# A change to a kernel

A Trainium2 kernel in raw Bass. Each change is traced through the code before it is run; then its result is given, and at the end why.

## The inputs

From the reference program:

~~~python
kernel_name = 'mk_flamingo_gated_d1_seqx_r4_e6f380'
~~~

The reference program's inputs, by name, type and shape:

~~~text
x: float32 [8, 512, 256]
ctx_1024: float32 [8, 512, 256]
g_xattn: float32 [1]
g_ffn: float32 [1]
L0_xattn_igate_w: float32 [8, 768]
L0_xattn_igate_b: float32 [8]
L0_xattn_fgate_w: float32 [8, 768]
L0_xattn_fgate_b: float32 [8]
L0_xattn_ln_scale: float32 [256]
L0_ffn_w1: float32 [8, 704, 256]
L0_ffn_w2: float32 [8, 256, 704]
L0_ffn_w3: float32 [8, 704, 256]
L0_ffn_new_w1: float32 [1, 704, 256]
L0_ffn_new_w2: float32 [1, 256, 704]
L0_ffn_new_w3: float32 [1, 704, 256]
L0_ffn_gate_weight: float32 [8, 256]
L0_ffn_new_gate_weight: float32 [1, 256]
L0_ffn_gate_bias: float32 [1]
~~~

## The kernel

This version passes the check below. Parts that the changes do not touch are left out, as marked.

~~~python
from contextlib import ExitStack
import concourse.bass as bass
from concourse import mybir
ALU = mybir.AluOpType
ACT = mybir.ActivationFunctionType
AX = mybir.AxisListType
F32 = mybir.dt.float32
BF16 = mybir.dt.bfloat16
I32 = mybir.dt.int32
U32 = mybir.dt.uint32
P = 128
NB, S, D, NH = 8, 512, 256, 8
DH = D // NH
DV = DH + 1
NC = S // P
NT = NB * NC
BH = NB * NH
TOK = NB * S
NE, HID, TOPK = 9, 704, 2
KD = D // P
HG = 4
NM = 6
HREM = HID - 5 * P
W13 = KD * 2 * HID
W2C = NM * D
WE = W13 + W2C
WALL = NE * WE
WCH = WALL // NT
SLOT = 256
FULL, HALF = 32, 8
GRP = FULL // HALF + 1
# ... lines 32 to 38 stand in the diff
SCALE = float(1.0 / DH ** 0.5)
NEG = -1e30
def build(nc, x, kv, wgate, fib, lnrow, gsc, wroute, rbias, wts, out):
    with ExitStack() as ctx:
        def sb(name, shape, dt=F32):
            return ctx.enter_context(nc.sbuf_tensor(name, shape, dt))
        def sem(name):
            return ctx.enter_context(nc.semaphore(name))
        def dram(name, shape, dt):
            return nc.dram_tensor(name, shape, dt, kind="Internal").ap()
        e_d = dram("e_d", [BH, S], F32); dec_d = dram("dec_d", [BH, NC], F32)
        a_d = dram("a_d", [2 * NB, 3, HG, S], BF16); m_d = dram("m_d", [2 * NB, HG, 3, S], BF16)
        w_d = dram("w_d", [P, 2, WALL], BF16)
        y_d = dram("y_d", [TOK, YW], F32)
        bank = ctx.enter_context(nc.psum_tensor("bank", [P, 8, 512], F32))
        rowj = sb("rowj", [P, P]); rowjb = sb("rowjb", [P, P], BF16); pairj = sb("pairj", [P, HALF]); pcol = sb("pcol", [P, 1]); blk = sb("blk", [P, HG * DV])
        tokp1 = sb("tokp1", [P, NT])
        identf = sb("identf", [P, P]); identb = sb("identb", [P, P], BF16)
        upperb = sb("upperb", [P, P], BF16); onesb = sb("onesb", [P, P], BF16)
        maskb = sb("maskb", [P, P], BF16); sel12 = sb("sel12", [12, HG])
        selt = sb("selt", [12, HG]); blkm = sb("blkm", [P, HG * DV]); blkt = sb("blkt", [P, HG * DV])
        eps_c = sb("eps_c", [P, 1]); neps_c = sb("neps_c", [P, 1]); revj = sb("revj", [P, NE]); one_c = sb("one_c", [P, 1])
        ones_row = sb("ones_row", [P, S])
        wg = sb("wg", [P, 6, 2 * NH]); wwin = sb("wwin", [P, 4, 3 * BH]); fib_s = sb("fib_s", [1, P])
        lnr = sb("lnr", [P, D]); gs = sb("gs", [P, 2]); tg = sb("tg", [P, 2]); lsg = sb("lsg", [P, D])
        wr = sb("wr", [P, KD, NE]); rb = sb("rb", [P, NE])
        col = sb("col", [P, NT, 2 * NH]); dec = sb("dec", [P, NB, 2, NC])
# ... lines 66 to 73 left out
        qT = attn("qT", [P, NB, NC, D]); kT = attn("kT", [P, NB, NC, D])
        vb = [attn(f"vb{w}", [P, NC, NH * DV]) for w in range(2)]; qE = [attn(f"qE{w}", [P, D]) for w in range(2)]
        asb = [attn(f"asb{w}", [24, 2, S], BF16) for w in range(2)]; mx = [attn(f"mx{w}", [24, 2, HG, S], BF16) for w in range(2)]
        vp = [attn(f"vp{w}", [P, 2, NH, DV], BF16) for w in range(2)]
# ... lines 78 to 80 left out
        wst = [attn(f"wst{w}", [P, WCH]) for w in range(2)]
        whl = [attn(f"whl{w}", [P, 2, WCH], BF16) for w in range(2)]
# ... lines 83 to 89 left out
        ap = [late(f"ap{k}", [BH, S], BF16) for k in range(3)]
        mp = [late(f"mp{k}", [BH, S], BF16) for k in range(3)]
        gE = late("gE", [BH, S]); gd = late("gd", [BH, NC]); gdx = late("gdx", [BH, NC])
# ... lines 93 to 96 left out
        xa = [early(f"xa{n}", [P, NC, D]) for n in range(NB)]
# ... lines 98 to 100 left out
        gw = early("gw", [BH, S]); gn = early("gn", [BH, S])
        g1 = early("g1", [BH, S]); g2 = early("g2", [BH, S]); g3 = early("g3", [BH, S])
        ga = early("ga", [BH, S]); gm = early("gm", [BH, S]); lf = early("lf", [BH, S]); cs = early("cs", [BH, S])
        r1 = early("r1", [BH, S]); r2 = early("r2", [BH, S])
# ... lines 105 to 108 left out
        a_x = [sem(f"a_x{n}") for n in range(NB)]; a_k = [sem(f"a_k{n}") for n in range(NB)]
        a_st = sem("a_st"); a_mv = sem("a_mv"); a_lv = sem("a_lv"); a_rs = sem("a_rs"); a_q = sem("a_q")
        a_tr = sem("a_tr"); a_qt = sem("a_qt"); a_gp = sem("a_gp")
        g_act = sem("g_act"); g_pl = sem("g_pl"); g_dve = sem("g_dve"); g_am = sem("g_am"); g_col = sem("g_col")
        g_dec = sem("g_dec"); g_e = sem("g_e"); s_dec = sem("s_dec"); g_cols = sem("g_cols")
        b_kv = [sem(f"b_kv{w}") for w in range(2)]
# ... lines 115 to 117 left out
        b_h = sem("b_h"); b_n = sem("b_n"); b_ho = sem("b_ho")
        b_Ch = sem("b_Ch"); b_Cl = sem("b_Cl"); b_vh = sem("b_vh"); b_vl = sem("b_vl")
        w_in = [sem(f"w_in{w}") for w in range(2)]; w_hi = sem("w_hi"); w_lo = sem("w_lo")
# ... lines 121 to 123 left out
        c_lp = sem("c_lp"); c_lg = sem("c_lg"); c_x2o = [sem(f"c_x2o{c}") for c in range(NC)]; c_yo = [sem(f"c_yo{c}") for c in range(NC)]
# ... lines 125 to 127 left out
        def ge(eng, sem, val):
            if isinstance(val, int):
                if val > 0:
                    eng.wait_ge(sem, val)
                return
            eng.wait_ge(sem, val)
            if eng.engine in (nc.sync.engine, nc.gpsimd.engine):
                fence(eng)
# ... lines 136 to 176 left out
        def wwin_dve(dve):
            dve.wait_ge(s_small, 16 * 6)
            dve.wait_ge(s_wz, 1)
            for n, i in enumerate((1, 0)):
                dst = wwin[:, :, BH * (n + 1):BH * (n + 1) + NH]
# ... lines 182 to 184 left out
        def mx_act(act, w):
            act.wait_ge(s_mz, 2 * w + 1)
            nc.scalar.copy(mx[w][0:12, :, :, :], sel12[:, :].unsqueeze(1).unsqueeze(3).to_broadcast([12, 2, HG, S])).then_inc(s_sel, 1)
# ... lines 188 to 204 left out
        def a_qn_dve(dve, n):
            ge(dve, a_rs, n + 1)
            ge(dve, a_tr, n * 2 - 2)
            for c in range(NC):
                t = n * NC + c
                nc.vector.tensor_scalar(qn[(n % 2) * NC + c][:, :], xa[n][:, c, :], mvA[:, t, 0:1], rsA[:, t:t + 1],
                                        ALU.subtract, ALU.mult).then_inc(a_q, 1)
        def a_norm_act(act, n):
            ts = slice(n * NC, (n + 1) * NC)
# ... lines 214 to 216 left out
            nc.scalar.activation(rsA[:, ts], lvA[:, ts], ACT.Exp, scale=-0.5).then_inc(a_rs, 1)
        def a_qt_act(act, n):
            for v in range(2):
                ge(act, a_tr, n * 2 + (v + 1))
                nc.scalar.copy(qT[:, n, 2 * v:2 * v + 2, :].rearrange("p c d -> p (c d)"),
# ... lines 222 to 226 left out
        def a_pe_gates(pe, n):
            o = BH - n * NH
# ... lines 229 to 231 left out
            ge(pe, a_qt, n * 2 + 2)
            for k in range(KD):
                mm = nc.tensor.matmul(GATES, wwin[:, k, o:o + P], qT[:, n, :, k * P:(k + 1) * P], start=False,
                                      stop=(n == NB - 1 and k == KD - 1))
            mm.then_inc(a_gp, 1)
        def a_pe_turn(pe, n):
            for v in range(2):
                ge(pe, a_q, n * NC + (2 * v + 2))
                ge(pe, a_qt, n * 2 + (v - 3))
                for j in range(2):
                    for k in range(KD):
                        mm = nc.tensor.transpose(bank[:, 2 * (n % 2) + v, (2 * j + k) * P:(2 * j + k + 1) * P],
                                                 qn[(n % 2) * NC + 2 * v + j][:, k * P:(k + 1) * P], identf[:, :])
                mm.then_inc(a_tr, 1)
        def ends(t):
            return t[:, :].rearrange("p (c s) -> p c s", c=NC)[:, :, P - 1:P]
        def g_actf_all(act):
            act.wait_ge(a_gp, NB)
            nc.scalar.activation(g1[:, :], GATES[0:BH, :], ACT.Abs).then_inc(g_act, 1)
            act.wait_ge(g_act, 1)
# ... lines 252 to 266 stand in the diff
                dst = col[:, :, k * NH:(k + 1) * NH].rearrange("p (b c) h -> p b c h", b=NB)
                if k == 0:
                    nc.scalar.copy(dst, src).then_inc(g_cols, 1)
# ... lines 270 to 276 stand in the diff
                                             identf[0:BH, 0:BH])
            mm.then_inc(g_col, 1)
            b_s_pe(pe, 0)
            pe.wait_ge(s_sel, 2)
            b_dl_pe(pe, 0)
            pe.wait_ge(g_cols, 2)
        def g_dvef(dve):
            V = nc.vector
            dve.wait_ge(g_act, 3)
            V.scalar_tensor_tensor(lf[:, :], GATES[0:BH, :], 0.0, g3[:, :], ALU.min, ALU.subtract).then_inc(g_dve, 1)
            dve.wait_ge(g_dve, 1)
            V.tensor_tensor_scan(cs[:, :], ones_row[0:BH, :], lf[:, :], 0.0, ALU.mult, ALU.add).then_inc(g_dve, 1)
            dve.wait_ge(g_dve, 2)
            V.tensor_tensor(ga[:, :], GATES[BH:2 * BH, :], cs[:, :], ALU.subtract).then_inc(g_dve, 1)
            dve.wait_ge(g_dve, 3)
            V.tensor_tensor_scan(gm[:, :], ga[:, :], ga[:, :], -3e38, ALU.max, ALU.max).then_inc(g_dve, 1)
            dve.wait_ge(g_dve, 4)
# ... lines 294 to 313 stand in the diff
            G.tensor_copy(ap[0][:, :], ga[:, :]).then_inc(g_pl, 1)
            pool.wait_ge(g_pl, 1)
            G.tensor_tensor(r1[:, :], ga[:, :], ap[0][:, :], ALU.subtract).then_inc(g_pl, 1)
            pool.wait_ge(g_pl, 2)
            G.tensor_copy(ap[1][:, :], r1[:, :]).then_inc(g_pl, 1)
            pool.wait_ge(g_pl, 3)
            G.tensor_tensor(ap[2][:, :], r1[:, :], ap[1][:, :], ALU.subtract).then_inc(g_pl, 1)
        def g_sync(sp):
# ... lines 322 to 334 stand in the diff
                sp.dma_start(dec[DH * j:DH * (j + 1), :, :, :], src.to_broadcast([DH, NB, 2, NC])).then_inc(s_dec, 16)
            sp.wait_ge(g_e, 16)
        UO = 2 * P
        LG0 = 2 * P
        vv = lambda t: vb[t // NC % 2][:, t % NC, :]
        hp = bank[:, 2, 0:NH * DV].rearrange("p (g h e) -> p g h e", g=2, e=DV)
        states = lambda t: t // NC * 3 + min(t % NC, 3)
        def b_am_sync(sp, b):
            w = b % 2
            sp.dma_start(asb[w][0:12, :, :], a_d[2 * b:2 * b + 2].rearrange("g k j s -> (k j) g s")).then_inc(b_am[w], 16)
            for j in range(HG):
                sp.dma_start(mx[w][12 + 3 * j:15 + 3 * j, :, j, :], m_d[2 * b:2 * b + 2, j].rearrange("g k s -> k g s")).then_inc(b_am[w], 16)
        def b_sync(sp, b):
            w = b % 2
            ge(sp, b_dl, 2 * NC * (b - 1))
            b_am_sync(sp, b)
            ge(sp, b_h, NC * (b - 1))
            sp.dma_start(vb[w][:, :, :], v_v[:, b * NC:(b + 1) * NC, D:D + NH * DV]).then_inc(b_kv[w], 16)
        def b_e_sync(sp, b):
            ge(sp, b_qe, (b - 1) * 3)
# ... lines 355 to 360 stand in the diff
            ge(sp, w_lo, n - 1)
            sp.dma_start(wst[w][:, :], wts[:, n * WCH:(n + 1) * WCH]).then_inc(w_in[w], 16)
        def w_hi_act(act, n):
            w = n % 2
            ge(act, w_in[w], 16 * (n // 2) + 16)
            ge(act, w_out[w], 16 * (n // 2))
            nc.scalar.copy(whl[w][:, 0, :], wst[w][:, :]).then_inc(w_hi, 1)
        def w_store(act, n):
            w = n % 2
            ge(act, w_lo, n + 1)
            ge(act, w_hi, n + 1)
            act.dma_start(w_d[:, :, n * WCH:(n + 1) * WCH], whl[w][:, :, :]).then_inc(w_out[w], 16)
        def w_pool(pool, n):
# ... lines 374 to 380 stand in the diff
            ge(pe, b_st, states(max(t - 1, 0)))
            for g in range(2):
                for j in range(HG):
                    rows = slice(DH * j, DH * (j + 1))
                    mm = nc.tensor.matmul(bank[:, 4 + j, g * P:(g + 1) * P], kT[rows, b, c, g * P:(g + 1) * P],
                                          qT[rows, b, c, g * P:(g + 1) * P], start=True, stop=True)
            if t and c:
                u = t - 1
                ge(pe, b_kw, states(u) + 1)
                for g in range(2):
                    mm = nc.tensor.matmul(bank[:, 4 + g, UO:UO + HG * DV], kw[u % 2][:, g * P:(g + 1) * P],
                                          vv(u)[:, g * HG * DV:(g + 1) * HG * DV], start=True, stop=True)
            mm.then_inc(b_s, 1)
        def b_dl_pe(pe, t):
            b, c = t // NC, t % NC
            w = b % 2
            ge(pe, b_am[w], (b // 2 + 1) * 16 * (1 + HG))
            for g in range(2):
                ge(pe, b_D, 2 * t + g - 1)
                dl = bank[:, g, :]
                nc.tensor.matmul(dl, identb[:, :], maskb[:, :].unsqueeze(1).to_broadcast([P, HG, P]),
# ... lines 402 to 404 left out
        def b_pv_pe(pe, t):
# ... lines 406 to 413 left out
            ge(pe, b_kv[b % 2], b // 2 * 16 + 16)
            ge(pe, b_vl, t + 1)
            for g in range(2):
                ge(pe, b_Ch, 2 * t + g + 1)
                k = 2 * (t % 2) + g
                for j in range(HG):
                    o = hp[:, g, j, :]
                    hd = g * HG + j
                    nc.tensor.matmul(o, Ch[k][:, j * P:(j + 1) * P], vp[t % 2][:, 0, hd, :], start=(c == 0 and hd == 0), stop=False)
                    nc.tensor.matmul(o, Ch[k][:, j * P:(j + 1) * P], vp[t % 2][:, 1, hd, :], start=False, stop=False)
                ge(pe, b_Cl, 2 * t + g + 1)
                for j in range(HG):
                    mm = nc.tensor.matmul(hp[:, g, j, :], Cl[k][:, j * P:(j + 1) * P], vp[t % 2][:, 0, g * HG + j, :],
                                          start=False, stop=(g == 1 and j == HG - 1))
            mm.then_inc(b_h, 1)
        def b_exp_act(act, t):
            for g in range(2):
                ge(act, b_dl, 2 * t + g + 1)
                ge(act, b_C, 2 * t + g - 3)
                nc.scalar.activation(Dm[t % 2][g][:, :], bank[:, g, :], ACT.Exp).then_inc(b_D, 1)
        def b_ch_act(act, t):
            ge(act, b_h, t - 1)
# ... lines 436 to 448 stand in the diff
            if c < NC - 1:
                ge(pool, b_kv[b % 2], b // 2 * 16 + 16)
                ge(pool, b_s, t)
                vk = vv(t).rearrange("p (h e) -> p h e", e=DV)[:, :, 0:DH]
                nc.gpsimd.tensor_tensor(kw[t % 2][:, :].rearrange("p (h e) -> p h e", e=DH), vk,
                                        col[:, t, 0:NH].unsqueeze(2).to_broadcast([P, NH, DH]), ALU.mult).then_inc(b_kw, 1)
        def b_qe_pool(pool, t):
            b, c = t // NC, t % NC
            if c:
                ge(pool, b_e[b % 2], 16 * HG * (b // 2 + 1))
                ge(pool, b_h, t - 1)
                nc.gpsimd.tensor_tensor(qE[t % 2][:, :].rearrange("p (g s) -> p g s", g=2),
                                        qT[:, b, c, :].rearrange("p (g s) -> p g s", g=2),
                                        EB[b % 2][:, :, c * P:(c + 1) * P], ALU.mult).then_inc(b_qe, 1)
        def b_c_dve(dve, t):
            for g in range(2):
                ge(dve, b_D, 2 * t + g + 1)
                ge(dve, b_s, t + 1)
                ge(dve, b_Ch, 2 * t + g - 3)
                ge(dve, b_Cl, 2 * t + g - 3)
# ... lines 469 to 471 left out
        def b_cl_dve(dve, t):
            ge(dve, b_h, t - 1)
            for g in range(2):
                k = 2 * (t % 2) + g
                ge(dve, b_Ch, 2 * t + g + 1)
                nc.vector.tensor_tensor(Cl[k][:, :], Cm[t % 2][g][:, :], Ch[k][:, :], ALU.subtract).then_inc(b_Cl, 1)
        def b_st_dve(dve, t):
            V = nc.vector
            b, c = t // NC, t % NC
            if c < NC - 1:
                ge(dve, b_s, t + 2)
                ub = bank[:, 4:6, UO:UO + HG * DV]
                mask = blkm[:, :].unsqueeze(1).to_broadcast([P, 2, HG * DV])
                if c == 0:
                    ge(dve, b_h, t)
                    V.scalar_tensor_tensor(St[0][:, :, :], ub, SCALE, mask, ALU.mult, ALU.mult).then_inc(b_st, 1)
                else:
# ... lines 489 to 492 left out
                    ge(dve, b_h, t)
                    for g in range(2):
                        ins = V.scalar_tensor_tensor(St[c % 2][:, g, :], St[1 - c % 2][:, g, :], dec[:, b, g, c:c + 1],
                                                     Ut[:, g, :], ALU.mult, ALU.add)
                    ins.then_inc(b_st, 1)
        def b_h_dve(dve, t):
            V = nc.vector
            c = t % NC
            ge(dve, b_h, t + 1)
            byg = lambda a: a.rearrange("p (g h) -> p g h", g=2)
            x = hp[:, :, :, DH]
            V.scalar_tensor_tensor(byg(n1[:, :]), x, N_EPS, byg(col[:, t, NH:2 * NH]), ALU.subtract, ALU.max, reverse0=True).then_inc(b_n, 1)
# ... lines 505 to 510 left out
            V.tensor_tensor(h[:, c, :].rearrange("p (g h e) -> p g h e", g=2, e=DH), hp[:, :, :, 0:DH],
                            byg(n3[:, :]).unsqueeze(3).to_broadcast([P, 2, HG, DH]), ALU.mult).then_inc(b_ho, 1)
# ... lines 513 to 522 left out
        def c_sth_dve(dve, t):
            V = nc.vector
            c = t % NC
            ge(dve, b_ho, t + 1)
            V.bn_stats(st2[:, c, :], h[:, c, :]).then_inc(c_st2, 1)
            ge(dve, c_st2, t + 1)
            ge(dve, c_xn, t - 3)
            V.bn_aggr(mv[:, c, 0, :], st2[:, c, :]).then_inc(c_mv2, 1)
        def c_stx_dve(dve, t):
            V = nc.vector
            c = t % NC
            ge(dve, c_x2, t + 1)
            V.bn_stats(st3[:, c, :], x2[:, c, :]).then_inc(c_st3, 1)
            ge(dve, c_st3, t + 1)
            ge(dve, c_y, t - 3)
            V.bn_aggr(mv[:, (c + 2) % NC, 1, :], st3[:, c, :]).then_inc(c_mv3, 1)
        def c_nb_dve(dve, t):
            r = t % NC
            lo, hi = (0 if t < NT else 1), (2 if t >= 2 else 1)
            ge(dve, c_rs, t + 1)
            ge(dve, c_mv2, min(t + 1, NT))
            ge(dve, c_mv3, t - 1)
            ge(dve, c_xn, t - 3)
            ge(dve, c_y, t - 5)
            nc.vector.scalar_tensor_tensor(nb[:, r, lo:hi], mv[:, r, lo:hi, 0], -1.0, rs[:, r, lo:hi], ALU.mult, ALU.mult).then_inc(c_nb, 1)
        def c_hn_act(act, t):
            c = t % NC
            ge(act, c_nb, t + 1)
            ge(act, c_y, t - 3)
            ge(act, c_x2o[c], 16 * (t // NC))
            nc.scalar.activation(x2[:, c, :], h[:, c, :], ACT.Identity, bias=nb[:, c, 0:1], scale=rs[:, c, 0:1]).then_inc(c_xn, 1)
        def c_y_act(act, t):
            c = t % NC
            r = (c + 2) % NC
            ge(act, c_nb, t + 3)
            ge(act, c_yT, t - 3)
            ge(act, c_yo[c], 16 * (t // NC))
            nc.scalar.activation(y[:, c, :], x2[:, c, :], ACT.Identity, bias=nb[:, r, 1:2], scale=rs[:, r, 1:2]).then_inc(c_y, 1)
        def c_rs_act(act, t):
            r = t % NC
            lo, hi = (0 if t < NT else 1), (2 if t >= 2 else 1)
            ge(act, c_mv2, min(t + 1, NT))
            ge(act, c_mv3, t - 1)
            ge(act, c_xn, t - 3)
            ge(act, c_y, t - 5)
            nc.scalar.activation(lv[:, r, lo:hi], mv[:, r, lo:hi, 1], ACT.Ln, bias=eps_c[:, 0:1]).then_inc(c_lv, 1)
            ge(act, c_lv, t + 1)
            nc.scalar.activation(rs[:, r, lo:hi], lv[:, r, lo:hi], ACT.Exp, scale=-0.5).then_inc(c_rs, 1)
        def c_yc_act(act, t):
            ge(act, c_yT, t + 1)
            ge(act, c_lp, t - 1)
            nc.scalar.copy(yT[t % 2][:, :, :].rearrange("p k t -> p (k t)"), bank[:, 3, 0:KD * P]).then_inc(c_yc, 1)
        def c_lg_act(act, b):
            ge(act, c_lp, NC * (b + 1))
            nc.scalar.copy(lg[:, b * NC:(b + 1) * NC, :].rearrange("p c e -> p (c e)"),
# ... lines 578 to 583 left out
            ge(pool, c_xa, t + 1)
            ge(pool, c_x[b % 2], 16 * (b // 2) + 16)
            G.tensor_tensor(x2[:, c, :], x2[:, c, :], xc[b % 2][:, c, :], ALU.add).then_inc(c_x2, 1)
        def c_T_pe(pe, t):
            ge(pe, c_y, t + 1)
            ge(pe, c_yc, t)
            for k in range(KD):
                mm = nc.tensor.transpose(bank[:, 3, k * P:(k + 1) * P], y[:, t % NC, k * P:(k + 1) * P], identf[:, :])
            mm.then_inc(c_yT, 1)
        def c_lg_pe(pe, t):
            b, c = t // NC, t % NC
            ge(pe, c_yc, t + 1)
            ge(pe, c_lg, b)
            for k in range(KD):
                mm = nc.tensor.matmul(bank[:, 3, LG0 + c * NE:LG0 + (c + 1) * NE], yT[t % 2][:, k, :], wr[:, k, :],
                                      start=(k == 0), stop=(k == KD - 1))
            mm.then_inc(c_lp, 1)
        def slot_pe(pe, t):
            if 0 <= t < NT:
                b_pv_pe(pe, t)
            if 1 <= t + 2 < NT:
# ... lines 605 to 647 stand in the diff
            if 1 <= t + 2 < NT:
                b_kw_pool(pool, t + 2)
            if 0 <= t + 1 < NT:
                b_qe_pool(pool, t + 1)
            if 1 <= t + 1 < NT:
# ... lines 653 to 670 stand in the diff
                c_y_store(sp, t - 4)
        zr = sb("zr", [P, NT, NE]); s2 = sb("s2", [P, NT, NE]); V1 = sb("V1", [P, 2, NT]); W1 = sb("W1", [P, 2, NT]); er = sb("er", [P, NT, NE]); sc = sb("sc", [P, NT, NE]); sr = sb("sr", [P, NT, NE])
        den = sb("den", [P, NT]); rd = sb("rd", [P, NT]); ck = sb("ck", [P, 2, NT]);
        Mk = sb("Mk", [P, 2, NE, NT]); Mb = sb("Mb", [P, NE, NT], BF16)
        cwm = sb("cwm", [P, 2, NT, NE]); cw16 = sb("cw16", [P, NT, 16])
        tot = sb("tot", [P, NE, NT]); Ci = sb("Ci", [P, NE, NT]); Cx = sb("Cx", [P, NE, NT]); pos = sb("pos", [P, NE, NT])
        pos2 = sb("pos2", [P, NE, NT])
        ne_ = sb("ne_", [P, NE]); nei = sb("nei", [P, NE], I32); nun = sb("nun", [P, NE], I32); npr = sb("npr", [P, NE], I32)
        unf = sb("unf", [P, NE]); prf = sb("prf", [P, NE]); odf = sb("odf", [P, NE])
        PI = sb("PI", [P, NE]); PX = sb("PX", [P, NE]); OI = sb("OI", [P, NE]); OX = sb("OX", [P, NE])
        off = sb("off", [P, NE]); thr = sb("thr", [P, NE]); ob1 = sb("ob1", [P, NE]); ob2 = sb("ob2", [P, NE])
        h0 = sb("h0", [P, 1]); t256 = sb("t256", [P, 1]); hx = sb("hx", [P, NE]); odb = sb("odb", [P, NE]); jmp = sb("jmp", [P, NE])
        fg = sb("fg", [P, FULL, NE]); hg = sb("hg", [P, HALF, NE]); hq = sb("hq", [P, HALF, NE])
        hn_ = sb("hn_", [P, HALF]); hn2 = sb("hn2", [P, HALF]); hpi = sb("hpi", [P, HALF]); hoi = sb("hoi", [P, HALF])
        hod = sb("hod", [P, HALF]); nef = sb("nef", [P, FULL]); past = sb("past", [P, NE, NT])
        pk = sb("pk", [P, 2, NE, NT]); pk1 = sb("pk1", [P, 2, NT]); pki = sb("pki", [P, 2, NT], I32)
        qki = sb("qki", [P, 2, NT], I32); qk = sb("qk", [P, 2, NT]); rk = sb("rk", [P, 2, NT])
        eoff = sb("eoff", [1, STEPS], I32); esm = sb("esm", [P, HALF, GRP])
        rkb = sb("rkb", [P, 2, NT], BF16); qkb = sb("qkb", [P, 2, NT], BF16)
        R_ = [sb(f"R{w}", [P, 2, NC, P], BF16) for w in range(2)]; Qe = [sb(f"Qe{w}", [P, 2, NC, NQ], BF16) for w in range(2)]
        Qv = [sb(f"Qv{w}", [P, 2, NC, 2, NQ], BF16) for w in range(2)]; T1 = sb("T1", [P, NQ])
# ... lines 692 to 698 left out
        def r_score_dve(dve, i):
# ... lines 700 to 702 left out
            V.tensor_tensor(zr[:, a:z, :], lg[:, a:z, :], rb[:, :].unsqueeze(1).to_broadcast([P, z - a, NE]), ALU.add).then_inc(r_act, 1)
        def r_score_act(act, i):
            a, z = PARTS[i]
            act.wait_ge(r_act, 2 * i + 1)
            nc.scalar.activation(er[:, a:z, :], zr[:, a:z, :], ACT.Exp, scale=-1.0).then_inc(r_act, 1)
        def r_choose_dve(dve, i):
# ... lines 709 to 712 left out
            def step(ins):
                done[0] += 1
                ins.then_inc(r_top, 1)
                dve.wait_ge(r_top, done[0])
            rev = revj[:, :].unsqueeze(1).to_broadcast([P, n, NE])
            per = lambda v: v.unsqueeze(2).to_broadcast([P, n, NE])
# ... lines 719 to 731 left out
        def r_dve(dve):
            V = nc.vector
            n = [0]
            def step(ins):
                n[0] += 1
                ins.then_inc(r_ch, 1)
# ... lines 738 to 743 left out
            step(V.scalar_tensor_tensor(ck[:, :, :], V1[:, :, :], tg[:, 1:2], rd[:, :].unsqueeze(1).to_broadcast([P, 2, NT]),
                                        ALU.mult, ALU.mult))
            V.tensor_tensor(Mb[:, :, :], Mk[:, 0, :, :], Mk[:, 1, :, :], ALU.add).then_inc(r_mb, 1)
            for k in range(2):
                step(V.tensor_tensor(cwm[:, k, :, :], Mk[:, k, :, :].rearrange("p e t -> p t e"),
                                     ck[:, k, :].unsqueeze(2).to_broadcast([P, NT, NE]), ALU.mult))
# ... lines 750 to 756 left out
            step(V.tensor_tensor(Cx[:, :, :], Ci[:, :, :], tot[:, :, :], ALU.subtract))
            step(V.tensor_tensor(ne_[:, :], Ci[:, :, NT - 1], Cx[:, :, 0], ALU.subtract))
# ... lines 759 to 765 left out
            V.tensor_tensor(PX[:, :], PI[:, :], prf[:, :], ALU.subtract)
            step(V.tensor_tensor_scan(OI[:, :], ones_row[:, 0:NE], odf[:, :], 0.0, ALU.mult, ALU.add))
            V.tensor_tensor(OX[:, :], OI[:, :], odf[:, :], ALU.subtract)
            V.tensor_scalar(h0[:, :], PI[:, NE - 1:NE], -float(FULL), 0.0, ALU.add, ALU.max)
            V.tensor_scalar(t256[:, :], PI[:, NE - 1:NE], float(SLOT), None, ALU.mult)
            V.scalar_tensor_tensor(off[:, :], PX[:, :], float(SLOT), Cx[:, :, 0], ALU.mult, ALU.subtract)
            step(V.scalar_tensor_tensor(thr[:, :], prf[:, :], float(SLOT), Cx[:, :, 0], ALU.mult, ALU.add))
            V.scalar_tensor_tensor(hx[:, :], h0[:, 0:1].to_broadcast([P, NE]), 2.0, OX[:, :], ALU.mult, ALU.add)
# ... lines 774 to 776 left out
            step(V.tensor_tensor(past[:, :, :], pos[:, :, :], thr[:, :].unsqueeze(2).to_broadcast([P, NE, NT]), ALU.is_ge))
            V.tensor_tensor(ob2[:, :], t256[:, 0:1].to_broadcast([P, NE]), ob1[:, :], ALU.subtract)
            step(V.tensor_tensor(pos2[:, :, :], pos[:, :, :], off[:, :].unsqueeze(2).to_broadcast([P, NE, NT]), ALU.add))
            step(V.scalar_tensor_tensor(odb[:, :], hx[:, :], float(HALF), ob2[:, :], ALU.is_ge, ALU.mult))
            step(V.tensor_tensor(odb[:, :], odb[:, :], ob1[:, :], ALU.add))
            step(V.tensor_tensor(odb[:, :], odb[:, :], thr[:, :], ALU.subtract))
            step(V.tensor_tensor(jmp[:, :], odb[:, :], off[:, :], ALU.subtract))
            step(V.tensor_tensor(past[:, :, :], past[:, :, :], jmp[:, :].unsqueeze(2).to_broadcast([P, NE, NT]), ALU.mult))
# ... lines 785 to 793 left out
            V.tensor_tensor(fg[:, :, :], PI[:, :].unsqueeze(1).to_broadcast([P, FULL, NE]),
                            rowj[:, 0:FULL].unsqueeze(2).to_broadcast([P, FULL, NE]), ALU.is_le)
            V.tensor_tensor(hg[:, :, :], PI[:, :].unsqueeze(1).to_broadcast([P, HALF, NE]),
                            pairj[:, :].unsqueeze(2).to_broadcast([P, HALF, NE]), ALU.is_le)
            step(V.scalar_tensor_tensor(hod[:, :], h0[:, 0:1].to_broadcast([P, HALF]), -2.0, rowj[:, 0:HALF], ALU.mult, ALU.add))
            V.tensor_reduce(nef[:, :], fg[:, :, :], AX.X, ALU.add)
            V.tensor_reduce(hpi[:, :], hg[:, :, :], AX.X, ALU.add)
            step(V.tensor_tensor(hq[:, :, :], OI[:, :].unsqueeze(1).to_broadcast([P, HALF, NE]),
                                 hod[:, :].unsqueeze(2).to_broadcast([P, HALF, NE]), ALU.is_le))
# ... lines 803 to 811 left out
            for i in range(NB):
                r_onehot_dve(dve, i)
            V.tensor_tensor(TE[:, :, :], esm[:, :, :].rearrange("p g f -> p (g f)").unsqueeze(2).to_broadcast([P, STEPS, NE]),
                            rowj[:, 0:NE].unsqueeze(1).to_broadcast([P, STEPS, NE]), ALU.is_equal).then_inc(r_tab, 1)
# ... lines 816 to 821 left out
        def r_onehot_dve(dve, i):
# ... lines 823 to 825 left out
            V.tensor_tensor(Qe[w][:, :, :, :], rowjb[:, 0:NQ].unsqueeze(1).unsqueeze(1).to_broadcast([P, 2, NC, NQ]),
                            qkb[:, :, t0:t0 + NC].unsqueeze(3).to_broadcast([P, 2, NC, NQ]), ALU.is_equal).then_inc(r_Q, 1)
            ge(dve, r_mm, i - 1)
            V.tensor_tensor(R_[w][:, :, :, :], rowjb[:, :].unsqueeze(1).unsqueeze(1).to_broadcast([P, 2, NC, P]),
                            rkb[:, :, t0:t0 + NC].unsqueeze(3).to_broadcast([P, 2, NC, P]), ALU.is_equal).then_inc(r_R, 1)
        def r_onehot_act(act, i):
# ... lines 832 to 836 left out
            for t in range(NC):
                ins = nc.scalar.activation(Qv[w][:, :, t, 1, :], Qe[w][:, :, t, :], ACT.Copy, scale=float(t0 + t))
            ins.then_inc(r_qv, 1)
        def r_onehot_pe(pe, i):
# ... lines 841 to 843 left out
            for k in range(2):
                for t in range(NC):
                    mm = nc.tensor.matmul(bank[:, 2, 0:2 * NQ], R_[w][:, k, t, :], Qv[w][:, k, t, :, :].rearrange("p v q -> p (v q)"),
                                          start=(i == 0 and k == 0 and t == 0), stop=(i == NB - 1 and k == 1 and t == NC - 1))
            mm.then_inc(r_mm, 1)
        def r_tab_dve(dve):
            V = nc.vector
            dve.wait_ge(r_mm, NB)
# ... lines 852 to 954 left out
        def f_x_act(act, s):
# ... lines 956 to 958 left out
            nc.scalar.copy(xh[w][:, :, 0:N], XT(w)[:, :, 0:N]).then_inc(f_xh, 1)
        def f_x_dve(dve, s):
# ... lines 961 to 965 left out
            V.tensor_tensor(cwt[w][:, 0:nj, :], xg[w][:, 0:nj, D:D + NE], TE[:, s:s + 1, :].to_broadcast([P, nj, NE]),
# ... lines 967 to 969 left out
            V.tensor_tensor(xl[w][:, :, 0:N], XT(w)[:, :, 0:N], xh[w][:, :, 0:N], ALU.subtract).then_inc(f_xl, 1)
        def f_h_act(act, s):
            w, N = s % 2, tiles(s) * P
            def hi(m):
# ... lines 974 to 978 left out
                nc.scalar.copy(hh[w][0:K, m, 0:N], hf[m % 3][0:K, 0:N]).then_inc(f_hh, 1)
# ... lines 980 to 988 left out
        def f_h_dve(dve, s):
# ... lines 990 to 992 left out
            def lo(m):
# ... lines 994 to 997 left out
                if m < NM - 1:
                    V.tensor_tensor(hl_[w][:, m, 0:N], hf[m % 3][:, 0:N], hh[w][:, m, 0:N], ALU.subtract).then_inc(f_hl, 1)
                else:
                    V.tensor_tensor(hh[w][HREM:P, m, 0:N], hf[m % 3][0:HREM, 0:N], hh[w][0:HREM, m, 0:N],
                                    ALU.subtract).then_inc(f_hl, 1)
# ... lines 1003 to 1019 left out
        def f_e_dve(dve, s):
            w = s % 2
            ge(dve, f_y, s + 1)
            ge(dve, f_cws, s + 1)
            ge(dve, f_out, landed(s - 2))
            for j in range(tiles(s)):
                ins = nc.vector.tensor_scalar(res[w][:, j, :], bank[:, 6 + w, j * D:(j + 1) * D], cws[w][:, j:j + 1], None,
                                              ALU.mult)
            ins.then_inc(f_res, 1)
        block = ctx.enter_context(nc.Block())
        @block.sync
        def _(sp):
            a_x_sync(sp, 0)
            sp.dma_start(wg[:, :, :], wgate).then_inc(s_small, 16)
            sp.dma_start(fib_s[:, :], fib).then_inc(s_small, 16)
            sp.dma_start(lnr[:, :], lnrow).then_inc(s_small, 16)
            sp.dma_start(gs[:, :], gsc).then_inc(s_small, 16)
            sp.dma_start(wr[:, :, :], wroute).then_inc(s_small, 16)
            sp.dma_start(rb[:, :], rbias).then_inc(s_small, 16)
            for n in range(1, NB):
                a_x_sync(sp, n)
                a_k_sync(sp, n - 1)
            a_k_sync(sp, NB - 1)
            for n in range(2):
# ... lines 1044 to 1050 stand in the diff
            sp.wait_ge(s_mz, 4)
# ... lines 1052 to 1058 stand in the diff
                sp.wait_ge(w_out[w], 16 * NT // 2)
            sp.wait_ge(r_cw, 2)
            for c in range(NC):
                sp.wait_ge(c_yo[c], 16 * NB)
            sp.dma_start(y_d[:, D:YW].rearrange("(t p) e -> p t e", p=P), cw16[:, :, :]).then_inc(r_cwo, 16)
            sp.wait_ge(r_eoff, 1)
            f_w1_sync(sp, 0, 0)
            f_w1_sync(sp, 1, 1)
            for s in range(4):
                f_w2_sync(sp, s, s % 2)
                f_w1_sync(sp, s + 2, (s + 2) % W3)
            with sp.Fori(0, (STEPS - 4) // 6 - 1) as i:
                for u in range(6):
                    f_w2_sync(sp, i * 6 + (u + 4), u % 2)
                    f_w1_sync(sp, i * 6 + (u + 6), u % W3)
            for s in range(STEPS - 6, STEPS):
                f_w2_sync(sp, s, s % 2)
                if s + 2 < STEPS:
                    f_w1_sync(sp, s + 2, (s + 2) % W3)
        @block.scalar
        def _(act):
            act.wait_ge(s_const, NCONST)
            consts_act(act)
            nc.scalar.preload_act_table_set("natural_log_exp_and_others")
            mx_act(act, 0)
            a_norm_act(act, 0)
            for n in range(NB):
# ... lines 1086 to 1097 stand in the diff
                    r_score_act(act, 0)
            r_score_act(act, 1)
            for i in range(NB):
                r_onehot_act(act, i)
            f_x_act(act, 0)
            for s in range(STEPS):
                f_h_act(act, s)
                if s + 1 < STEPS:
                    f_x_act(act, s + 1)
        @block.vector
        def _(dve):
            consts_dve(dve)
            a_stats_dve(dve, 0)
            wwin_dve(dve)
            a_stats_dve(dve, 1)
            for n in range(NB):
                a_qn_dve(dve, n)
                if n < NB - 2:
                    a_stats_dve(dve, n + 2)
            lsg_dve(dve)
            g_dvef(dve)
            for t in range(-2, NT + 3):
                slot_dve(dve, t)
                if t == NT:
                    r_score_dve(dve, 0)
            r_choose_dve(dve, 0)
            r_dve(dve)
            r_tab_dve(dve)
            f_x_dve(dve, 0)
            for s in range(STEPS):
                f_h_dve(dve, s)
                if s + 1 < STEPS:
                    f_x_dve(dve, s + 1)
                if s:
                    f_e_dve(dve, s - 1)
            f_e_dve(dve, STEPS - 1)
        @block.gpsimd
        def _(pool):
            consts_pool(pool)
            pool.wait_ge(s_lsg, 1)
# ... lines 1138 to 1148 stand in the diff
            pool.wait_ge(r_cwo, 16)
            for c in range(NC):
                pool.wait_ge(c_x2o[c], 16 * NB)
            for s in range(3):
                f_gather(pool, s)
            for s in range(3, STEPS):
                f_gather(pool, s)
                f_scatter(pool, s - 3)
            for s in range(STEPS - 3, STEPS):
                f_scatter(pool, s)
            pool.wait_ge(f_out, landed(STEPS - 1))
        @block.tensor
        def _(pe):
            pe.wait_ge(s_const, NCONST)
            a_pe_bias(pe)
            a_pe_turn(pe, 0)
            pe.wait_ge(s_wwin, 4)
            for n in range(NB):
                if n < NB - 1:
                    a_pe_turn(pe, n + 1)
                a_pe_gates(pe, n)
# ... lines 1170 to 1176 left out
            for i in range(NB):
                r_onehot_pe(pe, i)
            for i in range(14):
                nc.tensor.matmul(bank[:, 5, :], identb[:, :], maskb[:, :].unsqueeze(1).to_broadcast([P, HG, P]),
# ... lines 1181 to 1190 left out
def layout(i):
# ... lines 1192 to 1200 left out
    fib = np.concatenate([np.tile(a['L0_xattn_fgate_b'], NB), np.tile(a['L0_xattn_igate_b'], NB)])[None]
# ... lines 1202 to 1218 left out
def kernel(**inputs):
# ... lines 1220 to 1232 left out
    return r.results[0]["out_0"].reshape(NB, S, D)
~~~

## The check

Each version is built for the chip and then run in the instruction-level simulator with its race detector on. The run must end, and the outputs must be finite and agree with the reference within bounds. A version can fail by a data race, a semaphore race, a deadlock, NaN or inf, wrong values, a read of memory that it has not written, or a refusal by the build. The simulator fills memory that was never written with NaN and refuses most reads of bytes that still belong to an earlier tile. The race detector takes semaphore waits and drains, with what follows from them, as order. Queue order serves between TensorE's matmuls and transposes, except in the row-tile case below; on another engine it does not order a compute instruction's write after an earlier compute instruction's read, whatever the distance. It also counts as data races, when nothing orders them, two engines on one PSUM bank and 32-partition quadrant, reads included; two matmuls from different row tiles of one tiling mode into one bank and quadrant; and two Pool instructions in which different Q7 cores both read or both write the same 16 partitions, the cores being counted from each operand's start partition. A wait on an engine's compute instruction covers its earlier compute instructions. Most reads of SBUF or PSUM bytes last written under another tensor's name are refused, padding included.

## Change 1, to the kernel above

~~~diff
--- before.py
+++ after.py
@@ -32,7 +32,7 @@
 STEPS = FULL + HALF
 NQ = 2 * FULL + HALF
 W3 = 3
-NAHEAD = 4
+NAHEAD = 3
 YW = D + 16
 SKIP = 8192.0
 LN_EPS, N_EPS, TOP_EPS = 1e-5, 1e-6, 1e-20
@@ -252,15 +252,17 @@
             nc.scalar.activation(g2[:, :], g1[:, :], ACT.Exp, scale=-1.0).then_inc(g_act, 1)
             act.wait_ge(g_act, 2)
             nc.scalar.activation(g3[:, :], g2[:, :], ACT.Ln, bias=one_c[0:BH, 0:1]).then_inc(g_act, 1)
-            for n in range(2):
-                w_store(act, n)
-                w_hi_act(act, n + 2)
-            mx_act(act, 1)
-            act.wait_ge(g_dve, 14)
+            w_store(act, 0)
+            w_store(act, 1)
+            w_hi_act(act, 2)
+            act.wait_ge(g_dve, 6)
+            nc.scalar.activation(gdx[:, :], gd[:, :], ACT.Exp).then_inc(g_act, 1)
+            act.wait_ge(g_dve, 9)
+            nc.scalar.activation(gE[:, :], g2[:, :], ACT.Exp).then_inc(g_act, 1)
+            act.wait_ge(g_dve, 10)
             nc.scalar.activation(gw[:, :], g1[:, :], ACT.Exp).then_inc(g_act, 1)
+            act.wait_ge(g_dve, 11)
             nc.scalar.activation(gn[:, :], g3[:, :], ACT.Exp, scale=-1.0).then_inc(g_act, 1)
-            nc.scalar.activation(gdx[:, :], gd[:, :], ACT.Exp).then_inc(g_act, 1)
-            nc.scalar.activation(gE[:, :], g2[:, :], ACT.Exp).then_inc(g_act, 1)
             act.wait_ge(g_col, 1)
             for k in range(2):
                 src = bank[:, 2 + k, 0:NC * BH].rearrange("p (c b h) -> p b c h", c=NC, b=NB)
@@ -270,7 +272,7 @@
                 else:
                     nc.scalar.activation(dst, src, ACT.Identity, bias=neps_c[:, 0:1]).then_inc(g_cols, 1)
         def g_pe_all(pe):
-            pe.wait_ge(g_act, 5)
+            pe.wait_ge(g_act, 7)
             for k, src in enumerate((gw, gn)):
                 for c in range(NC):
                     mm = nc.tensor.transpose(bank[:, 2 + k, c * BH:(c + 1) * BH], src[:, c * P:(c + 1) * P],
@@ -294,20 +296,20 @@
             c4 = lambda t: t[:, :].rearrange("p (c s) -> p c s", c=NC)
             m_end = ends(gm)
             me = c4(gm)[:, :, P - 1]
+            V.memset(gd[:, 0:1], 0.0).then_inc(g_dve, 1)
+            V.tensor_tensor(gd[:, 1:NC], me[:, 0:NC - 1], me[:, 1:NC], ALU.subtract).then_inc(g_dve, 1)
             V.tensor_scalar(mp[0][:, :], gm[:, :], -1.0, None, ALU.mult).then_inc(g_dve, 1)
-            dve.wait_ge(g_dve, 5)
-            V.scalar_tensor_tensor(r2[:, :], gm[:, :], -1.0, mp[0][:, :], ALU.mult, ALU.subtract).then_inc(g_dve, 1)
-            V.memset(gd[:, 0:1], 0.0).then_inc(g_dve, 1)
-            dve.wait_ge(g_dve, 6)
-            V.tensor_copy(mp[1][:, :], r2[:, :]).then_inc(g_dve, 1)
-            V.tensor_tensor(gd[:, 1:NC], me[:, 0:NC - 1], me[:, 1:NC], ALU.subtract).then_inc(g_dve, 1)
-            dve.wait_ge(g_dve, 8)
-            V.tensor_tensor(mp[2][:, :], r2[:, :], mp[1][:, :], ALU.subtract).then_inc(g_dve, 1)
-            V.tensor_tensor(c4(g1), c4(ga), m_end.to_broadcast([BH, NC, P]), ALU.subtract).then_inc(g_dve, 1)
             V.memset(g2[:, 0:P], 0.0).then_inc(g_dve, 1)
             V.tensor_tensor(c4(g2)[:, 1:NC, :], m_end[:, 0:NC - 1, :].to_broadcast([BH, NC - 1, P]), c4(gm)[:, 1:NC, :],
                             ALU.subtract).then_inc(g_dve, 1)
+            V.tensor_tensor(c4(g1), c4(ga), m_end.to_broadcast([BH, NC, P]), ALU.subtract).then_inc(g_dve, 1)
             V.tensor_tensor(g3[:, :], cs[:, :], gm[:, :], ALU.add).then_inc(g_dve, 1)
+            dve.wait_ge(g_dve, 7)
+            V.scalar_tensor_tensor(r2[:, :], gm[:, :], -1.0, mp[0][:, :], ALU.mult, ALU.subtract).then_inc(g_dve, 1)
+            dve.wait_ge(g_dve, 12)
+            V.tensor_copy(mp[1][:, :], r2[:, :]).then_inc(g_dve, 1)
+            dve.wait_ge(g_dve, 13)
+            V.tensor_tensor(mp[2][:, :], r2[:, :], mp[1][:, :], ALU.subtract).then_inc(g_dve, 1)
         def g_pool(pool):
             G = nc.gpsimd
             pool.wait_ge(g_dve, 3)
@@ -322,13 +324,14 @@
             for k in range(3):
                 sp.wait_ge(g_pl, (1, 3, 4)[k])
                 sp.dma_start(a_d[:, k, :, :], ap[k][:, :]).then_inc(g_am, 16)
-                sp.wait_ge(g_dve, (5, 8, 10)[k])
+                sp.wait_ge(g_dve, (7, 13, 14)[k])
                 sp.dma_start(m_d[:, :, k, :], mp[k][:, :]).then_inc(g_am, 16)
+                if k == 0:
+                    sp.wait_ge(g_act, 4)
+                    sp.dma_start(dec_d, gdx[:, :]).then_inc(g_dec, 16)
+                    sp.wait_ge(g_act, 5)
+                    sp.dma_start(e_d, gE[:, :]).then_inc(g_e, 16)
         def g_e_sync(sp):
-            sp.wait_ge(g_act, 6)
-            sp.dma_start(dec_d, gdx[:, :]).then_inc(g_dec, 16)
-            sp.wait_ge(g_act, 7)
-            sp.dma_start(e_d, gE[:, :]).then_inc(g_e, 16)
             sp.wait_ge(g_dec, 16)
             for j in range(HG):
                 src = dec_d.rearrange("(b g j) c -> j b g c", g=2, j=HG)[j:j + 1]
@@ -355,6 +358,10 @@
             src = e_d.rearrange("(b g j) s -> b j g s", g=2, j=HG)[b:b + 1].rearrange("o j g s -> (o j) g s")
             for j in range(HG):
                 sp.dma_start(EB[b % 2][DH * j:DH * (j + 1), :, :], src[j:j + 1].to_broadcast([DH, 2, S])).then_inc(b_e[b % 2], 16)
+        PIECE = {}
+        for t in range(NT):
+            if t not in (13, 30, 31) and len(PIECE) + NAHEAD < NT:
+                PIECE[t] = len(PIECE) + NAHEAD
         def w_sync(sp, n):
             w = n % 2
             ge(sp, w_hi, n - 1)
@@ -374,7 +381,11 @@
             w = n % 2
             ge(pool, w_hi, n + 1)
             ge(pool, w_out[w], 16 * (n // 2))
-            nc.gpsimd.tensor_tensor(whl[w][:, 1, :], wst[w][:, :], whl[w][:, 0, :], ALU.subtract).then_inc(w_lo, 1)
+            third = WCH // 3
+            for i in range(3):
+                cols = slice(i * third, (i + 1) * third)
+                ins = nc.gpsimd.tensor_tensor(whl[w][:, 1, cols], wst[w][:, cols], whl[w][:, 0, cols], ALU.subtract)
+            ins.then_inc(w_lo, 1)
         def b_s_pe(pe, t):
             b, c = t // NC, t % NC
             ge(pe, b_C, 2 * t)
@@ -436,13 +447,14 @@
             for g in range(2):
                 ge(act, b_C, 2 * t + g + 1)
                 nc.scalar.copy(Ch[2 * (t % 2) + g][:, :], Cm[t % 2][g][:, :]).then_inc(b_Ch, 1)
+        def b_vh_act(act, t):
+            b = t // NC
+            ge(act, b_kv[b % 2], b // 2 * 16 + 16)
+            ge(act, b_h, t - 1)
+            nc.scalar.copy(vp[t % 2][:, 0, :, :].rearrange("p h e -> p (h e)"), vv(t)).then_inc(b_vh, 1)
         def b_v_pool(pool, t):
-            b = t // NC
-            ge(pool, b_kv[b % 2], b // 2 * 16 + 16)
-            ge(pool, b_h, t - 1)
+            ge(pool, b_vh, t + 1)
             v3 = vv(t).rearrange("p (h e) -> p h e", e=DV)
-            nc.gpsimd.tensor_copy(vp[t % 2][:, 0, :, :], v3).then_inc(b_vh, 1)
-            ge(pool, b_vh, t + 1)
             nc.gpsimd.tensor_tensor(vp[t % 2][:, 1, :, :], v3, vp[t % 2][:, 0, :, :], ALU.subtract).then_inc(b_vl, 1)
         def b_kw_pool(pool, t):
             b, c = t // NC, t % NC
@@ -605,43 +617,48 @@
                 b_s_pe(pe, t + 2)
             if 1 <= t + 3 < NT:
                 b_dl_pe(pe, t + 3)
+            if 0 <= t - 4 < NT and t >= NT:
+                c_T_pe(pe, t - 4)
             if 0 <= t - 5 < NT:
                 c_lg_pe(pe, t - 5)
-            if 0 <= t - 4 < NT:
+            if 0 <= t - 4 < NT and t < NT:
                 c_T_pe(pe, t - 4)
         def slot_act(act, t):
+            if 0 <= t - 1 < NT:
+                c_hn_act(act, t - 1)
+            if 0 <= t - 3 < NT:
+                c_y_act(act, t - 3)
             if 1 <= t + 2 < NT:
                 b_exp_act(act, t + 2)
+            if 1 <= t + 1 < NT:
+                b_vh_act(act, t + 1)
             if 0 <= t - 5 < NT:
                 c_yc_act(act, t - 5)
             if t >= 9 and (t - 9) % NC == 0:
                 c_lg_act(act, (t - 9) // NC)
-            if 0 <= t - 1 < NT + 2:
-                c_rs_act(act, t - 1)
+            if 0 <= t < NT + 2:
+                c_rs_act(act, t)
+            if t in PIECE:
+                w_store(act, PIECE[t] - 1)
+            if t - 1 in PIECE and PIECE[t - 1] == NT - 1:
+                w_store(act, NT - 1)
             if 0 <= t + 2 < NT:
                 b_ch_act(act, t + 2)
-            n = t + NAHEAD
-            if t >= 0 and n < NT:
-                w_hi_act(act, n)
-            if 0 <= t - 1 < NT:
-                c_hn_act(act, t - 1)
-            if 0 <= t - 3 < NT:
-                c_y_act(act, t - 3)
-            if t >= 0 and n < NT + 1:
-                w_store(act, n - 1)
+            if t in PIECE:
+                w_hi_act(act, PIECE[t])
         def slot_dve(dve, t):
             if 0 <= t < NT:
                 b_h_dve(dve, t)
+            if 0 <= t < NT:
+                c_sth_dve(dve, t)
+            if 0 <= t - 2 < NT:
+                c_stx_dve(dve, t - 2)
             if 0 <= t + 1 < NT - 1:
                 b_st_dve(dve, t + 1)
             if 0 <= t + 2 < NT:
                 b_c_dve(dve, t + 2)
-            if 0 <= t - 1 < NT + 2:
-                c_nb_dve(dve, t - 1)
-            if 0 <= t < NT:
-                c_sth_dve(dve, t)
-            if 0 <= t - 2 < NT:
-                c_stx_dve(dve, t - 2)
+            if 0 <= t < NT + 2:
+                c_nb_dve(dve, t)
             if 0 <= t + 2 < NT:
                 b_cl_dve(dve, t + 2)
         def slot_pool(pool, t):
@@ -653,18 +670,18 @@
                 b_v_pool(pool, t + 1)
             if 0 <= t - 1 < NT:
                 c_pool(pool, t - 1)
-            if t >= 0 and t + NAHEAD < NT:
-                w_pool(pool, t + NAHEAD)
+            if t in PIECE:
+                w_pool(pool, PIECE[t])
         def slot_sync(sp, t):
             b, c = t // NC, t % NC
-            if t + NAHEAD < NT:
-                w_sync(sp, t + NAHEAD)
             if c == 0 and b + 1 < NB:
                 b_sync(sp, b + 1)
-            if c == 1 and 1 <= b and b + 1 < NB:
+            if c == 1 and b + 1 < NB:
                 b_e_sync(sp, b + 1)
             if c == 2 and 1 <= b + 1 < NB:
                 c_sync(sp, b + 1)
+            if t in PIECE and PIECE[t] + 1 < NT:
+                w_sync(sp, PIECE[t] + 1)
             if 0 <= t - 2 < NT:
                 c_x2_store(sp, t - 2)
             if 0 <= t - 4 < NT:
@@ -1044,7 +1061,7 @@
                 w_sync(sp, n)
             c_sync(sp, 0)
             sp.dma_start(vb[0][:, :, :], v_v[:, 0:NC, D:D + NH * DV]).then_inc(b_kv[0], 16)
-            for n in range(2, NAHEAD):
+            for n in range(2, NAHEAD + 1):
                 w_sync(sp, n)
             g_sync(sp)
             sp.wait_ge(g_am, 16 * 6)
@@ -1052,7 +1069,6 @@
             b_am_sync(sp, 0)
             g_e_sync(sp)
             b_e_sync(sp, 0)
-            b_e_sync(sp, 1)
             for t in range(NT + 4):
                 slot_sync(sp, t)
             for w in range(2):
@@ -1086,12 +1102,14 @@
                 if n < NB - 1:
                     a_norm_act(act, n + 1)
                 a_qt_act(act, n)
+                if n == 2:
+                    mx_act(act, 1)
             w_hi_act(act, 0)
             w_hi_act(act, 1)
             g_actf_all(act)
+            b_vh_act(act, 0)
             b_exp_act(act, 0)
             b_ch_act(act, 0)
-            w_store(act, 2)
             for t in range(-1, NT + 6):
                 slot_act(act, t)
                 if t == NT:
@@ -1138,11 +1156,11 @@
             for n in range(2):
                 w_pool(pool, n)
             g_pool(pool)
+            b_v_pool(pool, 0)
+            pool.wait_ge(g_cols, 2)
+            b_kw_pool(pool, 0)
             for n in range(2, NAHEAD):
                 w_pool(pool, n)
-            pool.wait_ge(g_cols, 2)
-            b_kw_pool(pool, 0)
-            b_v_pool(pool, 0)
             for t in range(-1, NT + 1):
                 slot_pool(pool, t)
             pool.wait_ge(r_tab, 8)
~~~

### Trace

1. The diff, in order.
- `NAHEAD` 4 to 3.
- `g_actf_all`: new order of gdx, gE, gw, gn, each behind a g_dve wait. `mx_act(act, 1)` moves into the norm loop.
- `g_pe_all` waits g_act 7.
- `g_dvef`: increments renumbered. `g_sync` waits change, and the dec_d and e_d stores move into it.
- New `PIECE` table for weight pieces (wst, whl; w_in, w_hi, w_lo, w_out).
- `w_pool` is split into three column ranges.
- The vp hi copy moves from Pool to ACT (`b_vh_act`, b_vh).
- `slot_pe`: for t >= NT, `c_T_pe` goes before `c_lg_pe` (bank 3; c_yT, c_lp).
- `slot_act` and `slot_dve` are reordered; rs and nb run one slot earlier.
- `slot_sync`, the sp prologue, the ACT prologue and the Pool prologue are reordered.

2. Gate numbering. After gm (4) come 5 memset gd, 6 gd, 7 mp0, 8 and 9 g2, 10 g1, 11 g3, 12 r2, 13 mp1, 14 mp2. ACT waits 6 for gdx, 9 for gE, 10 for gw and 11 for gn, and each source is complete at that count. The stores wait 7, 13 and 14 for mp0 to mp2, which also matches. g_act becomes 4 gdx, 5 gE, 6 gw, 7 gn; sp waits 4 and 5, PE waits 7. DVE overwrites g1, g2 and g3 only after `dve.wait_ge(g_act, 3)`, and g3's DVE read is lf, which is covered by the g_dve waits. The numbering holds.

3. Does sp hang inside `g_sync`? ACT must first do w_store 0 and 1 (w_lo 2, from Pool ahead of `g_pool`) and `w_hi_act(2)`, which needs w_in[0] at 32. `w_sync(2)` comes from `range(2, NAHEAD + 1)` before `g_sync`. No cycle. `mx_act(act, 1)` waits s_mz 3; that producer is in lines left out.

4. PIECE by hand: t=0 gives 3, t=12 gives 15, 13 is skipped, t=14 gives 16, t=29 gives 31. At t=0 ACT stores 2 and makes hi 3 from w_in[1]=32. At t=1 it stores 3 and makes hi 4, loaded by sp in slot 0. At t=14 it stores 15 and makes hi 16, loaded at t=12. Piece 31 is loaded at t=28, split at t=29 and stored at t=30 through `PIECE[t - 1] == NT - 1`. Each w_out ends at 256, as sp expects.

5. Thirds: WCH = 9·4352/32 = 1224 and 408·3 = 1224. The one increment on the last instruction covers the earlier ones by the check's rule.

6. vp hi on ACT: `ge(act, b_h, t - 1)` means pv(t-2) is done, so the slot is free. Pool waits `b_vh` t+1, and PE waits `b_vl` t+1, which carries the ACT write. vb reloads behind b_h, which covers this chain too. `b_v_pool(0)` waits for ACT after g_cols; ACT needs nothing later from Pool. Closed.

7. The rs and nb shift. In slot t DVE runs sth(t) and stx(t-2), ACT rs(t) needs c_mv2 t+1 and c_mv3 t-1, and DVE nb(t) then needs c_rs t+1. hn(t-1) and y(t-3) in slot t need c_nb t, from nb(t-1) in slot t-1. stx(t-2) needs c_x2 t-1, from Pool slot t-1 after hn(t-2) in ACT slot t-1. There is no cycle. The last trips nb(32) and nb(33) lie inside DVE's range up to NT+2.

8. `b_e_sync(1)` now runs at sp slot 1 and its wait is 0. EB[1] is first read by qe(5) in Pool slot 4. sp in slots 0 and 1 waits on nothing that late.

9. The drain order in `slot_pe`. All of this traffic is in bank 3: the transposes write columns 0 to 255 and the logits LG0 = 256 onward, on all 128 partitions. Is ACT's read of that bank still apart from PE's writes? For t < NT the order is lg(t-5), T(t-4). `c_yc_act` for t-4 waits c_yT t-3, set by T(t-4), so it covers lg(t-5) as well.

10. At t=32 PE issues T(28), then lg(27). T(28) waits c_y 29 and c_yc 28. lg(27) waits c_yc 28 and c_lg 6, all met by then. ACT slot 33 runs yc(28): `ge(act, c_yT, t + 1)` is 29, given by T(28), and `ge(act, c_lp, t - 1)` is 27, given by lg(26). lg(27) raises c_lp to 28, for which nothing here waits. So the ACT copy out of `bank[:, 3, 0:KD * P]` and lg(27)'s matmuls into bank 3 are unordered, in every quadrant.

11. Could another ACT wait close it? Earlier in slot 33, y(30) waits c_yT 27 and c_nb 33, neither of which follows lg(27). `c_lg_act(6)` waits c_lp 28 but stands after yc(28) in `slot_act`. `r_score_act(0)` in the loop can depend on c_lg only as far as batch 5 at that point, since c_lg_act(6) is later on the same ACT queue. Nothing closes it.

12. A second instance. At t=33 PE issues T(29) before lg(28). lg(28) has `ge(pe, c_lg, 7)`, the wait that used to stand ahead of T(29). T(29) itself needs only c_y 30 and c_yc 29, so once yc(28) ends it may write bank 3 while `c_lg_act(6)` reads bank 3's logits in ACT slot 33. This is unordered too. Disjoint columns do not help: the Trainium skill's PSUM page says accesses by two engines collide per bank and quadrant, not by address.

13. Does this also deadlock? T(29) needs yc(28), which needs only T(28) and lg(26); lg(28) needs c_lg_act(6), which needs lg(27). Everything progresses, so the run would end.

14. Weighing: the gate, weight and vp rearrangements hold. The PE drain swap leaves bank 3 shared by PE and ACT with no order, beginning with lg(27) against yc(28). Different columns are used, so the values would likely stay right in simulation, but the race detector counts the bank conflict on any schedule. The forecast is a data race on PSUM bank 3.

Verdict before the run: it fails with a data race (chance of passing: 5 in 100).

### Result

The version failed with a data race.

~~~text
PsumBankConflict: PSUM bank conflict (core 0): Activation READ(bank) and the earlier PE WRITE(bank) both use PSUM bank 3, partitions 0-31, and nothing orders them: the earlier instruction is PE instruction #1467 and engine Activation is only synchronized with PE instructions through #1465.
Prior Instruction I-10665 :  PE Matmult out=[dt.float32@bank_set+1819:[[4096, 128], [1, 9]]] in=[dt.float32@wr_set+9:[[18, 128], [1, 9]], dt.float32@yT1_set+128:[[256, 128], [1, 128]]] start_tensor_calc=False stop_tensor_calc=True tile_size=(128, 128) tile_position=(0, 0)  update:S[c_lp]++1
Current Instruction I-2239 : ACT TensorCopy wait:S[c_lp]>=27 out=[dt.float32@yT0_set:[[256, 128], [1, 256]]] in=[dt.float32@bank_set+1536:[[4096, 128], [1, 256]]]  update:S[c_yc]++1
~~~

## Trying a fix

Step 10 found it: PE #1467, writing `bank` at 1819, is `c_lg_pe(27)`, while ACT's copy is `c_yc_act(28)`, synchronized only through #1465, `c_T_pe(28)`. The drain needs logits before transposes. Restoring that order also cures step 12's instance through `c_lg`, without extra waits.

~~~diff
--- before.py
+++ after.py
@@ -618,9 +618,7 @@
             if 1 <= t + 3 < NT:
                 b_dl_pe(pe, t + 3)
-            if 0 <= t - 4 < NT and t >= NT:
-                c_T_pe(pe, t - 4)
             if 0 <= t - 5 < NT:
                 c_lg_pe(pe, t - 5)
-            if 0 <= t - 4 < NT and t < NT:
+            if 0 <= t - 4 < NT:
                 c_T_pe(pe, t - 4)
         def slot_act(act, t):
~~~

Now `c_yT` 29 comes from T(28), issued after lg(27), so yc(28) is ordered behind both. T(29) follows lg(28), whose wait for `c_lg` 7 covers the read by `c_lg_act(6)`. That wait is met after yc(28), so no cycle appears, and counts and storage stay unchanged. The remaining risk is a later fault in the router or expert phase, where lines are left out; the change barely touches those phases. Chance of passing: 92 in 100.

The patched version passed the check.

The pass confirms that the printed order of logits and transposes leaves no reported conflict on bank 3; step 12's pair was not shown failing, and the patched version was not run on a chip. The patch cures the fault. It gives up one part of the change, the drain transpose ahead of the logits. The drain does not strictly need logits before transposes: that part could stay with `ge(act, c_lp, t)` in `c_yc_act` and a `c_lg` wait in `c_T_pe`, untried.

## Why change 1 failed

The deciding rule is the check's bank and quadrant rule. The Trainium skill's PSUM page states the same hazard for silicon: a TensorE write and a ScalarE read overlapping in one bank and quadrant raise `PSUM_COLLISION`, and the read mostly returns wrong data, even at disjoint columns. Before the change PE issued lg(27) ahead of T(28), and a wait on a PE instruction covers its earlier ones. On a chip nothing forbids the overlap; how likely it is was not measured.

The trace in hindsight. The forecast was right, and steps 10 and 11 decided it. Step 12's second instance, T(29) writing bank 3 against `c_lg_act(6)`, follows from the code but no run shows it; the patched version lacks it, since lg(28), with `ge(pe, c_lg, 7)`, again precedes T(29). The patched version also shows that the gate, piece, vp and rs/nb rearrangements together pass the check. Step 3 left the s_mz producer to unseen lines, and step 11's remark on `r_score_act(0)` rests partly on left-out lines.

To carry over. When a change swaps two PE groups that write one PSUM bank, list which group each reader's semaphore wait covered only through PE order, and which group was held behind a reader only by a wait in the group ahead of it, and recount those waits in the new order, drain slots included.
